# A change to a kernel

A Trainium2 kernel in raw Bass for eight cores. Each change is traced through the code before it is run; then its result is given, and at the end why.

## The inputs

From the reference program:

~~~python
kernel_name = 'mk_xattn_ffn_d1_seqx_r4_cef4a8'
~~~

The reference program's inputs, by name, type and shape, before any split over the cores:

~~~text
x: float32 [16, 256, 512]
ctx_2048: float32 [16, 256, 512]
L0_xattn_Wq: float32 [256, 256]
L0_xattn_bq: float32 [256]
L0_xattn_Wk: float32 [256, 256]
L0_xattn_bk: float32 [256]
L0_xattn_Wv: float32 [256, 256]
L0_xattn_bv: float32 [256]
L0_xattn_Wo: float32 [256, 256]
L0_xattn_bo: float32 [256]
L0_ffn_A: float32 [8, 64, 512]
L0_ffn_B: float32 [8, 512, 64]
L0_ffn_Wr: float32 [8, 512]
L0_ffn_br: float32 [8]
~~~

## The kernel

This version passes the check below. Parts that the changes do not touch are left out, as marked.

~~~python
from contextlib import ExitStack
import concourse.bass as bass
from concourse import mybir
F32 = mybir.dt.float32
F32R = mybir.dt.float32r
ALU = mybir.AluOpType
ACT = mybir.ActivationFunctionType
X_AXIS = mybir.AxisListType.X
P = 128
CORES = 8
ALL_BATCHES, C, T = 16, 256, 512
BATCHES = ALL_BATCHES // CORES
HEADS, KC = 16, 16
SCALE = float(KC) ** -0.5
E, R, D = 8, 64, 512
EPS = 1e-5
CH = C // P
DCH = D // P
QUADS = HEADS // 4
PIECES = T // P
STEPS = QUADS * PIECES
PAIR_LAG = 11
LAG = (PAIR_LAG + 1) // 2
UNITS = 4 * STEPS
S1_BANKS = 3
S2_BANKS = 3
TURN_EVERY = UNITS // QUADS
WARM_UPS = 3
PAIRS = HEADS // 2
HALF = P // 2
PARTS = 3
SPARE = 3
NORM = 14
QUAD_NORM = [0, 3, 7, 10]
ROUTE = 10
BLOCKS = T // 32
V_ROW = 3 * (KC + 1) + 32
BANK_TURNS = {
    "side": [("q1", 0), ("q1", 1), ("v0", 1), ("v1", 1), ("out0", 0), ("out1", 0), ("x_turn0", 0), ("x_turn1", 0),
             ("hidden0", 0), ("hidden_turn1", 0), ("y1", 0)],
    "s2_bank0": [("k0", 0), ("v0", 0), ("q0", 1), ("x_turn0", 1), ("hidden_turn0", 1)],
    "s2_bank1": [("q0", 0), ("v1", 0), ("x_turn1", 1), ("hidden_turn1", 1)],
    "s2_bank2": [("k1", 0), ("k0", 1), ("logits0", 1), ("y1_end", 1)],
    "s1_bank0": [("logits0", 0), ("hidden1", 0), ("y0", 0), ("y0", 1)],
    "pv_bank": [("k1", 1), ("logits1", 1)],
    "s1_bank1": [("max7", 0), ("out0", 1), ("hidden0", 1), ("y1", 1)],
    "s1_bank2": [("logits1", 0), ("hidden_turn0", 0), ("out1", 1), ("hidden1", 1)],
}
PROJECTIONS = [["k0", "q0", "k1", "q1"], ["k0", "q0", "k1", "q1"]]
STEPS_ALL = BATCHES * STEPS
PE_AT = {
    "value_first": [(0, 1), (1, 0)],
    "key0": [(1, 1), (1, 1), (2, 0), (2, 1)], "query0": [(3, 0), (3, 0), (3, 1), (4, 0)],
    "key1": [(4, 1), (4, 1), (5, 0), (5, 1)], "query1": [(6, 0), (7, 0), (8, 0), (9, 0)],
    "value_second": [(10 + n, 0) for n in range(8)],
    "out": [(24, 0), (24, 1), (25, 1), (26, 0)], "x_turn": [(28, 0), (29, 0)],
    "expert_in0": [(30, 0), (30, 0), (30, 1), (31, 0)],
}
ACT_AT = {
    "value_first": (1, 0), "k0": (2, 4), "q0": (4, 3), "k1": (6, 0), "q1": (9, 2),
    "split_router": (5, 3), "value_second": [(13, 2), (17, 2)], "split_a": [(10, 2), (11, 2)],
    "split_b": [(20, 2), (21, 2)], "x_turn": [(28, 2), (29, 2)],
}
DVE_AT = {
    "residual": [(25, 0), (26, 2)], "statistics2": [(25, 1), (26, 3)], "aggregate2": [(25, 3), (27, 1)],
    "x_turn": [(28, 3), (29, 3)],
    "turn": [(4 * n + 9, 3) for n in range(BATCHES * QUADS - 2)],
    "normalise": [(10, 3), (14, 3), (18, 3), (22, 3), (27, 0), (30, 3)],
    "turn_back": {(16, 1): 1, (23, 3): 3},
}
def s1_slot(unit):
    return unit + max(0, (unit - 2) // TURN_EVERY)
def turn_slot(n):
    return TURN_EVERY * (n + 1) + 2 + n
LAST_UNITS = BATCHES * UNITS - TURN_EVERY
TAIL_UNITS = 4 * STEPS_ALL - 2 * PAIR_LAG
def s2_places():
    places, free, last = [], [], {}
    for unit in range(BATCHES * UNITS):
        bank = unit % S2_BANKS if unit < LAST_UNITS else (unit - LAST_UNITS) % (S2_BANKS + 1)
        places.append(bank)
        free.append(last.get(bank))
        last[bank] = unit
    return places, free
S2_PLACE, S2_FREE = s2_places()
def stand_alone(eng, sem):
    eng.sem_inc(sem, 1)
def xattn_experts(nc, x, ctx_in, wq_t, wk_t, wv_t, wo_t, bq, bk, bv, bo, a_t, b_t, wr_t, br, out):
    with ExitStack() as stack:
        def sb(name, shape, dt=F32):
            return stack.enter_context(nc.sbuf_tensor(name, shape, dt))
        def bank(name):
            return stack.enter_context(nc.psum_tensor(name, [P, 512], F32))
        def sem(name):
            return stack.enter_context(nc.semaphore(name))
        def split(name, shape):
            return sb(f"{name}_hi", shape, F32R), sb(f"{name}_lo", shape, F32R)
        wq_raw = sb("wq_raw", [P, CH, C])
        wk_raw = sb("wk_raw", [P, CH, C])
        wq = sb("wq", [P, CH, C])
        wk = sb("wk", [P, CH, C])
        wv = sb("wv", [P, CH, C])
        wo = sb("wo", [P, CH, C])
# ... lines 104 to 123 left out
        k_stack = [sb(f"k_stack{b}", [P, PAIRS, T], F32R) for b in range(BATCHES)]
        neg_max = sb("neg_max", [P, QUADS, 2, 2 * PIECES])
        max_rows = sb("max_rows", [4 * PIECES, 2, P], F32R)
        probs = sb("probs", [P, 2, 4, T])
        v_plain = sb("v_plain", [P, PIECES, C])
        v_ones = sb("v_ones", [P, QUADS, PIECES, V_ROW])
        turned = sb("turned", [P, BLOCKS, 32])
        inv_sum = sb("inv_sum", [P, BLOCKS, 1])
# ... lines 132 to 165 left out
        banks.update((f"s2_bank{n}", one) for n, one in enumerate(s2_bank[:S2_BANKS]))
        bank_of = {turn: banks[name] for name, turns in BANK_TURNS.items() for turn in turns}
        for n in range(BATCHES * QUADS - 1):
            bank_of[f"max{n}", 0] = s1_bank[turn_slot(n) % S1_BANKS]
        first_weights_in = [sem(f"{name}_in") for name in ("wk", "wq", "wv")]
# ... lines 171 to 229 left out
        def quad_v(q):
            return v_ones[:, q, :, 0:4 * (KC + 1)].rearrange("p s (i k) -> p s i k", k=KC + 1)
# ... lines 232 to 236 left out
        def projected(name, batch):
            return batch * 4 + PROJECTIONS[batch].index(name) + 1
        block = stack.enter_context(nc.Block())
        @block.sync
        def _(sp):
            def load_x(b):
                for c in range(CH):
                    sp.dma_start(xn[b][:, c, :], x_view[b, :, c, :]).then_inc(x_in[b][c], 16)
            def load_ctx(b):
                sp.dma_start(ctx[b][:, :, :], ctx_view[b, :, :, :]).then_inc(ctx_in_sem[b], 16)
# ... lines 247 to 260 left out
            def stack_chunk(b, c):
                stack_rows(f"k{c}", b)
                stack_rows(f"q{c}", b)
            def stack_max(n):
                b, q = n // QUADS, n % QUADS
                for m, done in enumerate((max_hi_done, max_lo_done)):
                    sp.wait_ge(done, n + 1)
                    to = q_stack[b][SPARE + 32 * m:P:HALF, 2 * q:2 * q + 2, :]
                    sp.dma_start(to.bitcast(F32), max_rows[:, m, :].bitcast(F32)).then_inc(max_rows_in[q], 16)
            def store(b, t):
                sp.wait_ge(y_done, b * 2 + (t + 1))
                stand_alone(sp, passed)
                sp.dma_start(out_view[b, :, t, :], y_out[:, t, :]).then_inc(out_stored[t], 16)
            def store_end(half):
                sp.wait_ge(y_done, 4 + half)
                stand_alone(sp, passed)
                to = slice(T // 2 * half, T // 2 * half + T // 2)
                sp.dma_start(out_view[1, :, 1, to], y_out[:, 1, to]).then_inc(out_stored[1], 16)
            def load_bias(to, bias, done):
                for side, half in enumerate(bias.rearrange("(m a) c -> a m c", a=2)[a] for a in range(2)):
                    sp.dma_start(to[HALF * side:HALF * side + HALF, :], half).then_inc(done, 16)
# ... lines 282 to 290 left out
            def load_later_weights():
                for to, src in later_loads:
                    sp.dma_start(to, src).then_inc(later_weights_in, 16)
                sp.wait_ge(qk_ready, projected("q1", 0))
                sp.wait_ge(v_ready, 2)
                for half in range(2):
                    sp.dma_start(a_raw[half][:, :, :], a_t[:, 2 * half:2 * half + 2, :]).then_inc(a_in, 16)
            def load_b():
                sp.wait_ge(qk_ready, projected("q1", 1))
                sp.wait_ge(v_ready, 4)
                for half in range(2):
                    sp.dma_start(b_raw[half][:, :, :], b_t[:, 2 * half:2 * half + 2, :]).then_inc(b_in, 16)
            def load_x_again(b):
                for c in range(CH):
                    sp.wait_ge(stack_in[c], 2 * 96)
                sp.dma_start(x2[b], x_view[b, :, :, :]).then_inc(x_again_in[b], 16)
# ... lines 307 to 330 left out
        def _(pool):
# ... lines 332 to 344 left out
            def bias_v(b, q):
                pool.wait_ge(v_plain_done, b * 2 + 2)
                if b == 0 and q == 0:
                    pool.wait_ge(bv_in, 16)
                if b * STEPS + (4 * q + 4 - STEPS) > 0:
                    pool.wait_ge(pv_done, b * STEPS + (4 * q + 4 - STEPS))
                stand_alone(pool, passed)
                bias = bv_sb[:, 64 * q:64 * q + 64].rearrange("p (i k) -> p i k", k=KC)
                nc.gpsimd.tensor_tensor(
                    quad_v(q)[:, :, :, 0:KC], v_plain[:, :, 64 * q:64 * q + 64].rearrange("p s (i k) -> p s i k", k=KC),
                    bias.unsqueeze(1).to_broadcast([P, PIECES, 4, KC]), ALU.add).then_inc(v_ones_done, 1)
            def second_low(n):
                name = PROJECTIONS[1][n]
                hi, lo, c = *{"k": (k_hi, k_lo), "q": (q_hi, q_lo)}[name[0]], int(name[1])
                pool.wait_ge(qk_raw_done, n + 1)
                stand_alone(pool, passed)
                nc.gpsimd.tensor_tensor(lo[:, c, :], second_qk[n], hi[:, c, :], ALU.subtract).then_inc(qk_lo_done, 1)
            def normalise(batch, q):
                pool.wait_ge(norm_done, batch * NORM + (QUAD_NORM[q] + 2))
                stand_alone(pool, passed)
                half = slice(KC * (q % 2), KC * (q % 2) + KC)
                nc.gpsimd.tensor_tensor(normed[:, :, half], turned[:, :, 0:KC],
                                        inv_sum[:, :, :].to_broadcast([P, BLOCKS, KC]), ALU.mult).then_inc(norm_done, 1)
            def layernorm2(batch, c):
                pool.wait_ge(rstd2_done, batch * 2 + (c + 1))
                nc.gpsimd.tensor_scalar(xn2[:, c, :], x2[batch][:, c, :], mean_var2[:, c, 0:1], rstd2[:, c:c + 1],
                                        ALU.subtract, ALU.mult).then_inc(xn2_done, 1)
            def split_router():
                pool.wait_ge(weights_hi_done, 1)
                nc.gpsimd.tensor_tensor(wr_parts[1][:, :, :], wr_raw[:, :, :], wr_parts[0][:, :, :],
                                        ALU.subtract).then_inc(weights_lo_done, 1)
            def split_half(parts, raw, half, n):
                rows = slice(2 * half, 2 * half + 2)
                pool.wait_ge(weights_hi_done, n + 1)
                nc.gpsimd.tensor_tensor(parts[1][:, rows, :], raw[half][:, :, :], parts[0][:, rows, :],
                                        ALU.subtract).then_inc(weights_lo_done, 1)
            def root(b, stats, mean_var, var_eps, rstd, stats_sem, need, var_sem, var_count, rstd_sem):
                pool.wait_ge(stats_sem, need)
                stand_alone(pool, passed)
                nc.gpsimd.tensor_scalar(var_eps, mean_var, EPS, None, ALU.add).then_inc(var_sem, 1)
                pool.wait_ge(var_sem, var_count)
                nc.gpsimd.tensor_tensor(rstd, var_eps, minus_half[:, 0:rstd.shape[1]],
                                        ALU.pow).then_inc(rstd_sem, 1)
            def root1(batch):
                root(batch, stats1, mean_var1[:, :, 1], var_eps1[:, :], rstd1[:, :], stats1_done,
                     batch * 4 + 4, var1_done, batch + 1, rstd1_done)
            def set_shift1():
                nc.gpsimd.tensor_scalar(minus_mean1[:, :], mean_var1[:, :, 0], -1.0, None, ALU.mult).then_inc(shift1_done, 1)
                pool.wait_ge(rstd1_done, 2)
                pool.wait_ge(shift1_done, 1)
                nc.gpsimd.tensor_tensor(shift1[:, :], minus_mean1[:, :], rstd1[:, :], ALU.mult).then_inc(shift1_done, 1)
            nc.gpsimd.memset(q_stack[0][:, 4:8, :].bitcast(F32), 0.0).then_inc(q_stack_set[1], 1)
            root1(0)
            def root2(b, c):
                root(b, stats2, mean_var2[:, c:c + 1, 1], var_eps2[:, c:c + 1], rstd2[:, c:c + 1],
                     stats2_done, b * 4 + 2 * c + 2, var2_done, b * 2 + c + 1, rstd2_done)
# ... lines 401 to 416 left out
            bias_v(1, 2)
            normalise(0, 3)
            bias_v(1, 3)
            for c in range(CH):
                root2(0, c)
                layernorm2(0, c)
            normalise(1, 0)
            for c in range(CH):
                root2(1, c)
        @block.scalar
        def _(act):
            def exps(batch, step, i):
                act.wait_ge(s2_ready, batch * UNITS + (4 * step + i + 1))
                if i == 0:
                    if batch * STEPS + (step - 1) > 0:
                        act.wait_ge(pv_done, batch * STEPS + (step - 1))
                nc.scalar.activation(probs[:, step % 2, i ^ 1, :], s2_bank[S2_PLACE[batch * UNITS + 4 * step + i]][:, :], ACT.Exp,
                                     scale=SCALE).then_inc(exp_done, 1)
            def high_part(batch, name):
# ... lines 436 to 445 left out
            def v_out(batch, half):
                act.wait_ge(v_ready, batch * 2 + (half + 1))
                if batch * 4 > 0:
                    act.wait_ge(v_ones_done, batch * 4)
                nc.scalar.copy(v_plain[:, 2 * half:2 * half + 2, :].rearrange("p s c -> p (s c)"),
                               bank_of[f"v{half}", batch][:, :]).then_inc(v_plain_done, 1)
            def max_high(n):
                act.wait_ge(max_turned, n + 1)
                if n:
                    act.wait_ge(max_rows_in[(n - 1) % QUADS], 32 * ((n - 1) // QUADS + 1))
                nc.scalar.copy(max_rows[:, 0, :], bank_of[f"max{n}", 0][0:4 * PIECES, 0:P]).then_inc(max_hi_done, 1)
            def x_turn(batch, t):
                act.wait_ge(x_turned, batch * 2 + (t + 1))
                if batch > 0:
                    act.wait_ge(y_ready, t + 1)
                nc.scalar.copy(xn2_t_parts[0][:, t, :, :].rearrange("p d r -> p (d r)"),
                               bank_of[f"x_turn{t}", batch][:, :]).then_inc(xn2_t_hi_done, 1)
            def hidden_turn(batch, t):
                act.wait_ge(hidden_turned, batch * 2 + (t + 1))
                act.wait_ge(hidden_ready, batch * 2 + (t + 1))
                nc.scalar.copy(hidden_t_parts[0][:, t, :, :].rearrange("p d r -> p (d r)"),
                               bank_of[f"hidden_turn{t}", batch][:, :]).then_inc(hidden_t_hi_done, 1)
            def layernorm1(c):
                act.wait_ge(shift1_done, 2)
                nc.scalar.activation(xn[1][:, c, :], xn[1][:, c, :], ACT.Identity, bias=shift1[:, c:c + 1],
                                     scale=rstd1[:, c:c + 1]).then_inc(xn_done, 1)
            def pair_heads(to, raw, kc):
                nc.scalar.copy(to[:, kc, :].rearrange("p (c a m) -> p c a m", c=CH, a=2),
                               raw[:, kc, :].rearrange("p (c m a) -> p c a m", c=CH, a=2)).then_inc(weights_paired, 1)
            def fill_rows(to, value, done):
                wide = to.shape[1] * T
                act.wait_ge(ident_set, 4)
                nc.scalar.activation(to.rearrange("p h t -> p (h t)"), minus_half[:, 0:1].to_broadcast([P, wide]),
                                     ACT.Copy, bias=value, scale=0.0).then_inc(done, 1)
            def split_router():
                act.wait_ge(later_weights_in, 16 * len(later_loads))
                nc.scalar.copy(wr_parts[0][:, :, :], wr_raw[:, :, :]).then_inc(weights_hi_done, 1)
            def split_half(parts, raw, half, loaded):
                act.wait_ge(loaded, 32)
                nc.scalar.copy(parts[0][:, 2 * half:2 * half + 2, :], raw[half][:, :, :]).then_inc(weights_hi_done, 1)
            def logit_exp(batch, t):
                act.wait_ge(route_done, (batch * CH + t) * ROUTE + 3)
                nc.scalar.activation(exp_logit[:, t, :], below_top[:, t, :], ACT.Exp).then_inc(exp_logit_done, 1)
            def step(g):
                for i in range(5):
                    at = (g, i)
                    if at == ACT_AT["value_first"]:
                        v_out(0, 1)
                        fill_rows(q_stack[1][:, 4:8, :], 0.0, q_stack_set[CH])
                    for name in PROJECTIONS[1]:
                        if at == ACT_AT[name]:
                            high_part(1, name)
                    if at == ACT_AT["split_router"]:
                        split_router()
                    if at in ACT_AT["split_a"]:
                        split_half(a_parts, a_raw, ACT_AT["split_a"].index(at), a_in)
                    if at in ACT_AT["value_second"]:
                        v_out(1, ACT_AT["value_second"].index(at))
                    if at in ACT_AT["split_b"]:
                        split_half(b_parts, b_raw, ACT_AT["split_b"].index(at), b_in)
                    if at in ACT_AT["x_turn"]:
                        x_turn(0, ACT_AT["x_turn"].index(at))
                    if g % QUADS == 0 and g > 0 and i == 1:
                        max_high(g // QUADS - 1)
                    unit = 4 * g + i - 2 * PAIR_LAG
                    if i < 4 and unit >= 0:
                        exps(unit // UNITS, unit % UNITS // 4, unit % 4)
            def tail():
                max_high(BATCHES * QUADS - 1)
                for unit in range(TAIL_UNITS, BATCHES * UNITS):
                    exps(unit // UNITS, unit % UNITS // 4, unit % 4)
                    if unit == LAST_UNITS - 4:
                        logit_exp(0, 0)
                    if unit == LAST_UNITS - 1:
                        logit_exp(0, 1)
                hidden_turn(0, 1)
            fill_rows(q_stack[0][:, 0:4, :], 0.0, q_stack_set[0])
            for n, (to, raw) in enumerate(((wk, wk_raw), (wq, wq_raw))):
                act.wait_ge(first_weights_in[n], 16)
                for kc in range(CH):
                    pair_heads(to, raw, kc)
            act.wait_ge(bk_in, 32)
            high_part(0, "k0")
            act.wait_ge(bq_in, 32)
            for name in PROJECTIONS[0][1:]:
                high_part(0, name)
            v_out(0, 0)
            for c in range(CH):
                fill_rows(k_stack[1][:, 4 * c:4 * c + 4, :], 1.0, k_stack_set[CH])
                layernorm1(c)
            fill_rows(q_stack[1][:, 0:4, :], 0.0, q_stack_set[CH])
            for g in range(STEPS_ALL):
                step(g)
            tail()
            for t in range(CH):
                x_turn(1, t)
            for t in range(CH):
                logit_exp(1, t)
                hidden_turn(1, t)
        @block.vector
        def _(dve):
            def set_keys(c):
                nc.vector.memset(k_stack[0][:, 4 * c:4 * c + 4, :].bitcast(F32), 1.0).then_inc(k_stack_set[c], 1)
            def row_max(batch, q, piece, i):
                unit = batch * UNITS + 16 * q + 4 * piece + i
                dve.wait_ge(s1_ready, unit + 1)
                nc.vector.tensor_reduce(neg_max[:, q, i % 2, PIECES * (i // 2) + piece:PIECES * (i // 2) + piece + 1],
                                        s1_bank[s1_slot(unit) % S1_BANKS][:, :], X_AXIS, ALU.max,
                                        negate=True).then_inc(max_done, 1)
            def max_low(n):
                dve.wait_ge(max_hi_done, n + 1)
                nc.vector.tensor_tensor(max_rows[:, 1, :], bank_of[f"max{n}", 0][0:4 * PIECES, 0:P], max_rows[:, 0, :],
                                        ALU.subtract).then_inc(max_lo_done, 1)
            def low_part(name):
                chunk = int(name[1])
                hi, lo, bias = {"k": (k_hi, k_lo, bk_sb), "q": (q_hi, q_lo, bq_sb)}[name[0]]
                dve.wait_ge(qk_hi_done, projected(name, 0))
                nc.vector.scalar_tensor_tensor(
                    out=lo[:, chunk, :], in0=bank_of[name, 0][:, :], scalar=bias[:, chunk:chunk + 1],
                    in1=hi[:, chunk, :], op0=ALU.add, op1=ALU.subtract).then_inc(qk_lo_done, 1)
            def turn_quad(batch, q):
                first = batch * NORM + QUAD_NORM[q]
                if first > 0:
                    dve.wait_ge(norm_done, first)
                dve.wait_ge(pv_done, batch * STEPS + (4 * q + 4))
                nc.vector.transpose(turned[:, :, :].rearrange("p n k -> p (n k)"),
                                    pv_bank[:, :]).then_inc(norm_done, 1)
            def normalise(batch, q):
                first = batch * NORM + QUAD_NORM[q]
                dve.wait_ge(norm_done, first + 1)
                nc.vector.reciprocal(inv_sum[:, :, :], turned[:, :, KC:KC + 1]).then_inc(norm_done, 1)
                if batch == 0 or q == 0:
                    return
                dve.wait_ge(norm_done, first + 2)
                half = slice(KC * (q % 2), KC * (q % 2) + KC)
                nc.vector.tensor_tensor(normed[:, :, half], turned[:, :, 0:KC],
                                        inv_sum[:, :, :].to_broadcast([P, BLOCKS, KC]),
                                        ALU.mult).then_inc(norm_done, 1)
            def turn_back(batch, q):
                dve.wait_ge(norm_done, batch * NORM + (QUAD_NORM[q] + 3))
                if batch > 0:
                    dve.wait_ge(out_ready, batch * 2)
                nc.vector.transpose(heads[q // 2][:, :], normed[:, :, :].rearrange("p n k -> p (n k)")).then_inc(norm_done, 1)
            def hidden_high():
                dve.wait_ge(hidden_turned, 1)
                dve.wait_ge(hidden_ready, 1)
                nc.vector.tensor_copy(hidden_t_parts[0][:, 0, :, :].rearrange("p d r -> p (d r)"),
                                      bank_of["hidden_turn0", 0][:, :]).then_inc(hidden_t_hi_done, 1)
            def turned_low(batch, parts, name, t, need_sem, need, done):
                dve.wait_ge(need_sem, need)
                hi, lo = (part[:, t, :, :].rearrange("p d r -> p (d r)") for part in parts)
                nc.vector.tensor_tensor(lo, bank_of[f"{name}{t}", batch][:, :], hi, ALU.subtract).then_inc(done, 1)
            def statistics(c, source, stats, done):
                nc.vector.bn_stats(stats[:, c, :], source[:, c, :]).then_inc(done, 1)
            def mean_variance(batch, c, stats, mean_var, done, need):
                dve.wait_ge(done, batch * 4 + need)
                stand_alone(dve, passed)
                nc.vector.bn_aggr(mean_var[:, c, :], stats[:, c, :]).then_inc(done, 1)
            def scale_rows(c, to, source, mean_var, rstd, done):
                nc.vector.tensor_scalar(to[:, c, :], source[:, c, :], mean_var[:, c, 0:1], rstd[:, c:c + 1],
                                        ALU.subtract, ALU.mult).then_inc(done, 1)
            def statistics1(batch, c):
                dve.wait_ge(x_in[batch][c], 16)
                statistics(c, xn[batch], stats1, stats1_done)
            def layernorm1(c):
                dve.wait_ge(rstd1_done, 1)
                scale_rows(c, xn[0], xn[0], mean_var1, rstd1, xn_done)
            def residual(batch, c):
                dve.wait_ge(out_ready, batch * 2 + (c + 1))
                dve.wait_ge(later_weights_in, 16 * len(later_loads))
                dve.wait_ge(x_again_in[batch], 16)
                nc.vector.scalar_tensor_tensor(
                    out=x2[batch][:, c, :], in0=bank_of[f"out{c}", batch][:, :], scalar=bo_sb[:, c:c + 1],
                    in1=x2[batch][:, c, :], op0=ALU.add, op1=ALU.add).then_inc(x2_done, 1)
            def statistics2(batch, c):
                dve.wait_ge(x2_done, batch * 2 + (c + 1))
                statistics(c, x2[batch], stats2, stats2_done)
            def layernorm2(batch, c):
                dve.wait_ge(rstd2_done, batch * 2 + (c + 1))
                scale_rows(c, xn2, x2[batch], mean_var2, rstd2, xn2_done)
            def route_start(batch, t):
                n = (batch * CH + t) * ROUTE
                wide = [P, E]
                dve.wait_ge(logits_ready, batch * CH + (t + 1))
                nc.vector.tensor_tensor(logit[:, t, :], bank_of[f"logits{t}", batch][:, 0:E], br_sb[:, :],
                                        ALU.add).then_inc(route_done, 1)
                dve.wait_ge(route_done, n + 1)
                nc.vector.tensor_reduce(top[:, t, :], logit[:, t, :], X_AXIS, ALU.max).then_inc(route_done, 1)
                dve.wait_ge(route_done, n + 2)
                nc.vector.tensor_tensor(below_top[:, t, :], logit[:, t, :], top[:, t, :].to_broadcast(wide),
                                        ALU.subtract).then_inc(route_done, 1)
                nc.vector.tensor_tensor(is_top[:, t, :], logit[:, t, :], top[:, t, :].to_broadcast(wide),
                                        ALU.is_equal).then_inc(route_done, 1)
                dve.wait_ge(route_done, n + 4)
                nc.vector.tensor_tensor(top_rank[:, t, :], is_top[:, t, :], rank[:, t, :],
                                        ALU.mult).then_inc(route_done, 1)
                dve.wait_ge(route_done, n + 5)
                nc.vector.tensor_reduce(best_rank[:, t, :], top_rank[:, t, :], X_AXIS,
                                        ALU.max).then_inc(route_done, 1)
                dve.wait_ge(route_done, n + 6)
                nc.vector.tensor_tensor(chosen[:, t, :], top_rank[:, t, :], best_rank[:, t, :].to_broadcast(wide),
                                        ALU.is_equal).then_inc(route_done, 1)
            def route_gate(batch, t):
                n = (batch * CH + t) * ROUTE
                dve.wait_ge(exp_logit_done, batch * CH + (t + 1))
                nc.vector.tensor_reduce(exp_sum[:, t, :], exp_logit[:, t, :], X_AXIS,
                                        ALU.add).then_inc(route_done, 1)
                dve.wait_ge(route_done, n + 8)
                nc.vector.reciprocal(weight[:, t, :], exp_sum[:, t, :]).then_inc(route_done, 1)
                dve.wait_ge(route_done, n + 9)
                nc.vector.scalar_tensor_tensor(
                    out=gate[:, t, :], in0=chosen[:, t, :], scalar=1.0 / R, in1=weight[:, t, :].to_broadcast([P, E]),
                    op0=ALU.mult, op1=ALU.mult).then_inc(route_done, 1)
            def gate_hidden(batch, t):
                dve.wait_ge(route_done, (batch * CH + (t + 1)) * ROUTE)
                dve.wait_ge(hidden_ready, batch * 2 + (t + 1))
                nc.vector.tensor_tensor(
                    hidden[:, t, :].rearrange("p (e r) -> p e r", e=E),
                    bank_of[f"hidden{t}", batch][:, :].rearrange("p (e r) -> p e r", e=E),
                    gate[:, t, :].unsqueeze(2).to_broadcast([P, E, R]), ALU.mult).then_inc(hidden_done, 1)
            def result(batch, t):
                dve.wait_ge(y_ready, batch * 2 + (t + 1))
                if batch > 0:
                    dve.wait_ge(out_stored[t], batch * 16)
                nc.vector.tensor_tensor(y_out[:, t, :], bank_of[f"y{t}", batch][:, :], x2[batch][:, t, :],
                                        ALU.add).then_inc(y_done, 1)
            def result_end():
                for half in range(2):
                    dve.wait_ge(y_ready, 4 + half)
                    if half == 0:
                        dve.wait_ge(out_stored[1], 16)
                    to = slice(T // 2 * half, T // 2 * half + T // 2)
                    nc.vector.tensor_tensor(y_out[:, 1, to], bank_of[("y1", "y1_end")[half], 1][:, to], x2[1][:, 1, to],
                                            ALU.add).then_inc(y_done, 1)
            def step(g):
                for i in range(4):
                    at = (g, i)
                    row_max(g // STEPS, g % STEPS // PIECES, g % PIECES, i)
                    if g % QUADS == 0 and g > 0 and i == 1:
                        max_low(g // QUADS - 1)
                    if at in DVE_AT["normalise"]:
                        n = DVE_AT["normalise"].index(at)
                        normalise(n // QUADS, n % QUADS)
                    if at in DVE_AT["turn_back"]:
                        n = DVE_AT["turn_back"][at]
                        turn_back(n // QUADS, n % QUADS)
                    if at in DVE_AT["residual"]:
                        residual(0, DVE_AT["residual"].index(at))
                    if at in DVE_AT["statistics2"]:
                        statistics2(0, DVE_AT["statistics2"].index(at))
                    if at in DVE_AT["aggregate2"]:
                        c = DVE_AT["aggregate2"].index(at)
                        mean_variance(0, c, stats2, mean_var2, stats2_done, 2 * c + 1)
                    if at in DVE_AT["x_turn"]:
                        t = DVE_AT["x_turn"].index(at)
                        turned_low(0, xn2_t_parts, "x_turn", t, xn2_t_hi_done, t + 1, xn2_t_lo_done)
                    if at in DVE_AT["turn"]:
                        n = DVE_AT["turn"].index(at)
                        turn_quad(n // QUADS, n % QUADS)
            def tail():
                max_low(BATCHES * QUADS - 1)
                route_start(0, 0)
                turn_back(1, 1)
                route_gate(0, 0)
                gate_hidden(0, 0)
                route_start(0, 1)
                turn_quad(1, 2)
                route_gate(0, 1)
                normalise(1, 2)
                hidden_high()
                turned_low(0, hidden_t_parts, "hidden_turn", 0, hidden_t_hi_done, 1, hidden_t_lo_done)
                gate_hidden(0, 1)
            def finish():
                turn_quad(1, 3)
                normalise(1, 3)
                turn_back(1, 3)
                turned_low(0, hidden_t_parts, "hidden_turn", 1, hidden_t_hi_done, 2, hidden_t_lo_done)
                residual(1, 0)
                statistics2(1, 0)
                mean_variance(1, 0, stats2, mean_var2, stats2_done, 1)
                residual(1, 1)
                layernorm2(1, 0)
                statistics2(1, 1)
                mean_variance(1, 1, stats2, mean_var2, stats2_done, 3)
                result(0, 0)
                turned_low(1, xn2_t_parts, "x_turn", 0, xn2_t_hi_done, 3, xn2_t_lo_done)
                layernorm2(1, 1)
                result(0, 1)
                turned_low(1, xn2_t_parts, "x_turn", 1, xn2_t_hi_done, 4, xn2_t_lo_done)
                for t in range(CH):
                    route_start(1, t)
                    route_gate(1, t)
                    if t == 0:
                        gate_hidden(1, 0)
                turned_low(1, hidden_t_parts, "hidden_turn", 0, hidden_t_hi_done, 3, hidden_t_lo_done)
                gate_hidden(1, 1)
                turned_low(1, hidden_t_parts, "hidden_turn", 1, hidden_t_hi_done, 4, hidden_t_lo_done)
                result(1, 0)
                result_end()
# ... lines 745 to 751 left out
            set_keys(1)
            low_part("k0")
            low_part("q0")
            statistics1(1, 0)
            low_part("k1")
            statistics1(1, 1)
            for c in range(CH):
                mean_variance(1, c, stats1, mean_var1, stats1_done, 2 + c)
            low_part("q1")
            for g in range(STEPS_ALL):
                step(g)
            tail()
            finish()
        @block.tensor
        def _(pe):
            def operands(batch, s, i):
                q, piece = s // PIECES, s % PIECES
                rows, pair = slice(HALF * (i % 2), HALF * (i % 2) + HALF), 2 * q + i // 2
                return q_stack[batch][rows, pair, :], k_stack[batch][rows, pair, :], slice(P * piece, P * piece + P)
            def wait_for_slot(slot):
                last = slot - S1_BANKS
                turns = max(0, (last - 1) // (TURN_EVERY + 1))
                if turns and last == turn_slot(turns - 1):
                    pe.wait_ge(max_lo_done, turns)
                elif last >= 0:
                    pe.wait_ge(max_done, last - turns + 1)
            def scores_for_max(batch, s, i):
                q = s // PIECES
                if s % PIECES == 0 and i == 0:
                    if s % (2 * PIECES) == 0:
                        pe.wait_ge(stack_in[q // 2], batch * 96 + 96)
                slot = s1_slot(batch * UNITS + 4 * s + i)
                queries, keys, rows = operands(batch, s, i)
                wait_for_slot(slot)
                nc.tensor.matmul(s1_bank[slot % S1_BANKS][:, :], queries[:, rows], keys,
                                 start=True, stop=True).then_inc(s1_ready, 1)
            def scores_less_max(batch, s, i):
                q = s // PIECES
                if s % PIECES == 0 and i == 0:
                    pe.wait_ge(max_rows_in[q], batch * 32 + 32)
                    if batch == 0 and q == 0:
                        pe.wait_ge(v_plain_done, 2)
                        pe.wait_ge(qk_raw_done, 2)
                unit = batch * UNITS + 4 * s + i
                queries, keys, rows = operands(batch, s, i ^ 1)
                if S2_FREE[unit] is not None:
                    pe.wait_ge(exp_done, S2_FREE[unit] + 1)
                elif S2_PLACE[unit] == S2_BANKS:
                    pe.wait_ge(max_lo_done, BATCHES * QUADS)
                nc.tensor.matmul(s2_bank[S2_PLACE[unit]][:, :], keys[:, rows], queries,
                                 start=True, stop=True).then_inc(s2_ready, 1)
            def probs_times_v(batch, s):
                q, piece = s // PIECES, s % PIECES
                if piece == 0:
                    pe.wait_ge(v_ones_done, batch * 4 + (q + 1))
                    last = QUAD_NORM[q - 1] if q else QUAD_NORM[QUADS - 1] - NORM
                    if batch * NORM + (last + 1) > 0:
                        pe.wait_ge(norm_done, batch * NORM + (last + 1))
                    else:
                        pe.wait_ge(qk_raw_done, 3)
                pe.wait_ge(exp_done, batch * UNITS + (4 * s + 4))
                for i in range(4):
                    last = nc.tensor.matmul(pv_bank[32 * i:32 * i + 32, :], v_ones[:, q, piece, (KC + 1) * i:(KC + 1) * i + 32],
                                            probs[:, s % 2, i, :], start=piece == 0, stop=piece == PIECES - 1)
                last.then_inc(pv_done, 1)
# ... lines 817 to 834 left out
            def wait_for_bank(name, batch):
                if (name, batch) in bank_free:
                    pe.wait_ge(*bank_free[name, batch])
            def products(chunks):
                return [(part, other, chunk) for part, other in ((0, 0), (0, 1), (1, 0)) for chunk in range(chunks)]
            def project(name, batch, weights, source, c, kc, columns):
                last = nc.tensor.matmul(bank_of[name, batch][:, columns], weights[:, kc, P * c:P * c + P],
                                        source[batch][:, kc, columns], start=kc == 0, stop=kc == CH - 1)
                if kc == CH - 1 and columns.stop == T:
                    last.then_inc(qk_ready, 1)
            def key(batch, c, kc, columns):
                if kc == 0 and columns.start == 0:
                    wait_for_bank(f"k{c}", batch)
                    pe.wait_ge(ctx_in_sem[batch], 16)
                if batch == 0:
                    pe.wait_ge(weights_paired, kc + 1)
                project(f"k{c}", batch, wk, ctx, c, kc, columns)
            def query(batch, c, kc, columns):
                if kc == 0 and columns.start == 0:
                    wait_for_bank(f"q{c}", batch)
                    pe.wait_ge(xn_done, batch * 2 + 2)
                if batch == 0:
                    pe.wait_ge(weights_paired, CH + kc + 1)
                project(f"q{c}", batch, wq, xn, c, kc, columns)
            def value(batch, half, n, chunks):
# ... lines 860 to 867 left out
                if n == 1 and chunks[-1] == CH - 1:
                    last.then_inc(v_ready, 1)
            def output(batch, c, kc):
                if kc == 0:
                    wait_for_bank(f"out{c}", batch)
                    pe.wait_ge(later_weights_in, 16 * len(later_loads))
                pe.wait_ge(norm_done, batch * NORM + (QUAD_NORM[2 * kc + 1] + 4))
                last = nc.tensor.matmul(bank_of[f"out{c}", batch][:, :], wo[:, kc, P * c:P * c + P],
                                        heads[kc][:, :], start=kc == 0, stop=kc == 1)
                if kc == 1:
                    last.then_inc(out_ready, 1)
            def turn_max(n):
                if n < BATCHES * QUADS - 1:
                    wait_for_slot(turn_slot(n))
                else:
                    wait_for_bank(f"max{n}", 0)
                pe.wait_ge(max_done, TURN_EVERY * (n + 1))
                nc.tensor.matmul(bank_of[f"max{n}", 0][0:4 * PIECES, 0:P],
                                 neg_max[:, n % QUADS, :, :].rearrange("p a k -> p (a k)"),
                                 ident[:, :], start=True, stop=True).then_inc(max_turned, 1)
            def turn_x(batch, t):
                wait_for_bank(f"x_turn{t}", batch)
                pe.wait_ge(xn2_done, batch * 2 + (t + 1))
                for d in range(DCH):
                    last = nc.tensor.transpose(bank_of[f"x_turn{t}", batch][:, P * d:P * d + P],
                                               xn2[:, t, P * d:P * d + P], ident[:, :])
                last.then_inc(x_turned, 1)
            def router(batch, t):
                wait_for_bank(f"logits{t}", batch)
                pe.wait_ge(weights_lo_done, 1)
                pe.wait_ge(xn2_t_lo_done, batch * 2 + (t + 1))
                for n in range(12):
                    part, w_part, d = products(DCH)[n]
                    last = nc.tensor.matmul(bank_of[f"logits{t}", batch][:, 0:E], xn2_t_parts[part][:, t, d, :],
                                            wr_parts[w_part][:, d, :], start=n == 0, stop=n == 11)
                last.then_inc(logits_ready, 1)
            def expert_in(batch, t, unit):
                if unit == 0:
                    wait_for_bank(f"hidden{t}", batch)
                    pe.wait_ge(weights_lo_done, 3)
                    pe.wait_ge(xn2_t_hi_done, batch * 2 + (t + 1))
                for n in range(3 * unit, 3 * unit + 3):
                    if n == 2 * DCH:
                        pe.wait_ge(xn2_t_lo_done, batch * 2 + (t + 1))
                    part, a_part, d = products(DCH)[n]
                    last = nc.tensor.matmul(bank_of[f"hidden{t}", batch][:, :], xn2_t_parts[part][:, t, d, :],
                                            a_parts[a_part][:, d, :], start=n == 0, stop=n == 11)
                if unit == 3:
                    last.then_inc(hidden_ready, 1)
            def turn_hidden(batch, t):
                wait_for_bank(f"hidden_turn{t}", batch)
                pe.wait_ge(hidden_done, batch * 2 + (t + 1))
                for d in range(DCH):
                    last = nc.tensor.transpose(bank_of[f"hidden_turn{t}", batch][:, P * d:P * d + P],
                                               hidden[:, t, P * d:P * d + P], ident[:, :])
                last.then_inc(hidden_turned, 1)
            def expert_out(batch, t, unit):
                if unit == 0:
                    wait_for_bank(f"y{t}", batch)
                    pe.wait_ge(weights_lo_done, 5)
                    pe.wait_ge(hidden_t_hi_done, batch * 2 + (t + 1))
                for n in range(2 * unit, 2 * unit + 2):
                    if n == 2 * DCH:
                        pe.wait_ge(hidden_t_lo_done, batch * 2 + (t + 1))
                    part, b_part, d = products(DCH)[n]
                    last = nc.tensor.matmul(bank_of[f"y{t}", batch][:, :], hidden_t_parts[part][:, t, d, :],
                                            b_parts[b_part][:, d, :], start=n == 0, stop=n == 11)
                if unit == 5:
                    last.then_inc(y_ready, 1)
# ... lines 937 to 942 left out
                for n in range(12):
                    part, b_part, d = products(DCH)[n]
                    last = nc.tensor.matmul(bank_of[name, 1][:, to], hidden_t_parts[part][:, 1, d, :],
                                            b_parts[b_part][:, d, to], start=n == 0, stop=n == 11)
                last.then_inc(y_ready, 1)
            def beside(g, half):
                at = (g, half)
                if g % QUADS == 0 and g > 0 and half == 0:
                    turn_max(g // QUADS - 1)
                for n in range(2):
                    if at == PE_AT["value_first"][n]:
                        value(0, 1, n, range(CH))
                for c in range(CH):
                    for n in range(2 * CH):
                        columns = slice(T // 2 * (n // CH), T // 2 * (n // CH) + T // 2)
                        if at == PE_AT[f"key{c}"][n]:
                            key(1, c, n % CH, columns)
                        if at == PE_AT[f"query{c}"][n]:
                            query(1, c, n % CH, columns)
                for n in range(8):
                    if at == PE_AT["value_second"][n]:
                        value(1, n // 4, n // 2 % 2, [n % 2])
                for n in range(4):
                    if at == PE_AT["out"][n]:
                        output(0, n // 2, n % 2)
                if at in PE_AT["x_turn"]:
                    turn_x(0, PE_AT["x_turn"].index(at))
                for unit in range(4):
                    if at == PE_AT["expert_in0"][unit]:
                        expert_in(0, 0, unit)
            def step(g):
                for half in range(2):
                    for i in range(2 * half, 2 * half + 2):
                        scores_for_max(g // STEPS, g % STEPS, i)
                        if 4 * g + i >= 2 * PAIR_LAG:
                            less_max(4 * g + i - 2 * PAIR_LAG)
                    if half == 1 and g >= LAG:
                        probs_times_v((g - LAG) // STEPS, (g - LAG) % STEPS)
                    beside(g, half)
            def less_max(unit):
                scores_less_max(unit // UNITS, unit % UNITS // 4, unit % 4)
            def tail():
                units = iter(range(TAIL_UNITS, BATCHES * UNITS))
                def next_less_max(count):
                    for _ in range(count):
                        less_max(next(units))
                next_less_max(2)
                turn_max(BATCHES * QUADS - 1)
                router(0, 0)
                next_less_max(2)
                probs_times_v(1, 10)
                next_less_max(2)
                router(0, 1)
                expert_in(0, 1, 0)
                probs_times_v(1, 11)
                next_less_max(4)
                expert_in(0, 1, 1)
                turn_hidden(0, 0)
                next_less_max(2)
                probs_times_v(1, 12)
                next_less_max(2)
                expert_in(0, 1, 2)
                next_less_max(2)
                probs_times_v(1, 13)
                next_less_max(2)
                expert_in(0, 1, 3)
                next_less_max(2)
                probs_times_v(1, 14)
                next_less_max(2)
                output(1, 1, 0)
                expert_out(0, 0, 0)
                probs_times_v(1, 15)
            def finish():
                output(1, 0, 0)
                turn_hidden(0, 1)
                for unit in range(1, 3):
                    expert_out(0, 0, unit)
                for c in range(CH):
                    output(1, c, 1)
                for unit in range(3, 6):
                    expert_out(0, 0, unit)
                for unit in range(3):
                    expert_out(0, 1, unit)
                turn_x(1, 0)
                for unit in range(3, 6):
                    expert_out(0, 1, unit)
                expert_in(1, 0, 0)
                turn_x(1, 1)
                router(1, 0)
                for unit in range(1, 4):
                    expert_in(1, 0, unit)
                expert_in(1, 1, 0)
                router(1, 1)
                turn_hidden(1, 0)
                for unit in range(1, 4):
                    expert_in(1, 1, unit)
                for unit in range(3):
                    expert_out(1, 0, unit)
                turn_hidden(1, 1)
                for unit in range(3, 6):
                    expert_out(1, 0, unit)
                expert_out_end(0)
                expert_out_end(1)
# ... lines 1046 to 1054 left out
            for n in range(2):
                value(0, 0, n, range(CH))
            for g in range(STEPS_ALL):
                step(g)
            tail()
            finish()
def kernel(**inputs):
# ... lines 1062 to 1066 left out
    def columns(w):
        return w.reshape(w.shape[0], -1, P).transpose(2, 1, 0)
    def by_chunk(w):
        return w.reshape(CH, HEADS // CH, KC, -1).transpose(0, 2, 1, 3).reshape(HEADS * KC, -1)
    def chunks(v):
        return v.reshape(CH, P).transpose(1, 0)
# ... lines 1073 to 1090 left out
    args = [nc.dram_tensor(name, v.shape, mybir.dt.from_np(v.dtype), kind="ExternalInput").ap()
            for name, v in in_maps[0].items()]
    args.append(nc.dram_tensor("out_dram", (BATCHES, C, T), F32, kind="ExternalOutput").ap())
# ... lines 1094 to 1097 left out
~~~

## The check

Each version is built for the chip and then run in the instruction-level simulator with its race detector on. The run must end, and the outputs must be finite and agree with the reference within bounds. A version can fail by a data race, a semaphore race, a deadlock, NaN or inf, wrong values, a read of memory that it has not written, or a refusal by the build. The simulator fills memory that was never written with NaN and refuses most reads of bytes that still belong to an earlier tile.

## Change 1, to the kernel above

~~~diff
--- before.py
+++ after.py
@@ -19,8 +19,7 @@
 QUADS = HEADS // 4
 PIECES = T // P
 STEPS = QUADS * PIECES
-PAIR_LAG = 11
-LAG = (PAIR_LAG + 1) // 2
+LAG = 6
 UNITS = 4 * STEPS
 S1_BANKS = 3
 S2_BANKS = 3
@@ -51,29 +50,29 @@
 PE_AT = {
     "value_first": [(0, 1), (1, 0)],
     "key0": [(1, 1), (1, 1), (2, 0), (2, 1)], "query0": [(3, 0), (3, 0), (3, 1), (4, 0)],
-    "key1": [(4, 1), (4, 1), (5, 0), (5, 1)], "query1": [(6, 0), (7, 0), (8, 0), (9, 0)],
-    "value_second": [(10 + n, 0) for n in range(8)],
-    "out": [(24, 0), (24, 1), (25, 1), (26, 0)], "x_turn": [(28, 0), (29, 0)],
-    "expert_in0": [(30, 0), (30, 0), (30, 1), (31, 0)],
+    "key1": [(4, 1), (4, 1), (5, 0), (5, 1)], "query1": [(6, 0), (6, 1), (7, 1), (8, 1)],
+    "value_second": [(9 + n, 1) for n in range(8)],
+    "out": [(24, 1), (25, 0), (26, 0), (26, 1)], "x_turn": [(28, 1), (29, 1)],
+    "expert_in0": [(30, 0), (30, 0), (31, 0)],
 }
 ACT_AT = {
-    "value_first": (1, 0), "k0": (2, 4), "q0": (4, 3), "k1": (6, 0), "q1": (9, 2),
-    "split_router": (5, 3), "value_second": [(13, 2), (17, 2)], "split_a": [(10, 2), (11, 2)],
-    "split_b": [(20, 2), (21, 2)], "x_turn": [(28, 2), (29, 2)],
+    "value_first": (1, 0), "k0": (2, 4), "q0": (4, 3), "k1": (6, 0), "q1": (8, 4),
+    "split_router": (5, 3), "value_second": [(12, 4), (16, 4)], "split_a": [(9, 4), (10, 4)],
+    "split_b": [(20, 1), (21, 1)], "x_turn": [(29, 0), (30, 0)],
 }
 DVE_AT = {
-    "residual": [(25, 0), (26, 2)], "statistics2": [(25, 1), (26, 3)], "aggregate2": [(25, 3), (27, 1)],
-    "x_turn": [(28, 3), (29, 3)],
-    "turn": [(4 * n + 9, 3) for n in range(BATCHES * QUADS - 2)],
-    "normalise": [(10, 3), (14, 3), (18, 3), (22, 3), (27, 0), (30, 3)],
-    "turn_back": {(16, 1): 1, (23, 3): 3},
+    "residual": [(25, 2), (27, 0)], "statistics2": [(25, 3), (27, 1)], "aggregate2": [(26, 1), (27, 3)],
+    "x_turn": [(29, 1), (30, 1)],
+    "turn": [(4 * n + 10, 1) for n in range(BATCHES * QUADS - 2)],
+    "normalise": [(11, 1), (15, 1), (19, 1), (23, 1), (27, 2), (31, 1)],
+    "turn_back": {(16, 3): 1, (24, 1): 3},
 }
 def s1_slot(unit):
     return unit + max(0, (unit - 2) // TURN_EVERY)
 def turn_slot(n):
     return TURN_EVERY * (n + 1) + 2 + n
 LAST_UNITS = BATCHES * UNITS - TURN_EVERY
-TAIL_UNITS = 4 * STEPS_ALL - 2 * PAIR_LAG
+TAIL_UNITS = 4 * (STEPS_ALL - LAG)
 def s2_places():
     places, free, last = [], [], {}
     for unit in range(BATCHES * UNITS):
@@ -505,14 +504,14 @@
                         split_half(b_parts, b_raw, ACT_AT["split_b"].index(at), b_in)
                     if at in ACT_AT["x_turn"]:
                         x_turn(0, ACT_AT["x_turn"].index(at))
-                    if g % QUADS == 0 and g > 0 and i == 1:
+                    if g % QUADS == 0 and g > 0 and i == 2:
                         max_high(g // QUADS - 1)
-                    unit = 4 * g + i - 2 * PAIR_LAG
-                    if i < 4 and unit >= 0:
-                        exps(unit // UNITS, unit % UNITS // 4, unit % 4)
+                    if i < 4 and g >= LAG:
+                        exps((g - LAG) // STEPS, (g - LAG) % STEPS, i)
             def tail():
-                max_high(BATCHES * QUADS - 1)
                 for unit in range(TAIL_UNITS, BATCHES * UNITS):
+                    if unit == TAIL_UNITS + 1:
+                        max_high(BATCHES * QUADS - 1)
                     exps(unit // UNITS, unit % UNITS // 4, unit % 4)
                     if unit == LAST_UNITS - 4:
                         logit_exp(0, 0)
@@ -708,10 +707,10 @@
                 turn_back(1, 1)
                 route_gate(0, 0)
                 gate_hidden(0, 0)
+                turn_quad(1, 2)
                 route_start(0, 1)
-                turn_quad(1, 2)
+                normalise(1, 2)
                 route_gate(0, 1)
-                normalise(1, 2)
                 hidden_high()
                 turned_low(0, hidden_t_parts, "hidden_turn", 0, hidden_t_hi_done, 1, hidden_t_lo_done)
                 gate_hidden(0, 1)
@@ -967,49 +966,47 @@
                         output(0, n // 2, n % 2)
                 if at in PE_AT["x_turn"]:
                     turn_x(0, PE_AT["x_turn"].index(at))
-                for unit in range(4):
+                for unit in range(3):
                     if at == PE_AT["expert_in0"][unit]:
                         expert_in(0, 0, unit)
             def step(g):
                 for half in range(2):
                     for i in range(2 * half, 2 * half + 2):
                         scores_for_max(g // STEPS, g % STEPS, i)
-                        if 4 * g + i >= 2 * PAIR_LAG:
-                            less_max(4 * g + i - 2 * PAIR_LAG)
-                    if half == 1 and g >= LAG:
-                        probs_times_v((g - LAG) // STEPS, (g - LAG) % STEPS)
+                        if g >= LAG:
+                            scores_less_max((g - LAG) // STEPS, (g - LAG) % STEPS, i)
+                    if half == 0 and g > LAG:
+                        probs_times_v((g - LAG - 1) // STEPS, (g - LAG - 1) % STEPS)
                     beside(g, half)
-            def less_max(unit):
-                scores_less_max(unit // UNITS, unit % UNITS // 4, unit % 4)
             def tail():
                 units = iter(range(TAIL_UNITS, BATCHES * UNITS))
                 def next_less_max(count):
                     for _ in range(count):
-                        less_max(next(units))
+                        unit = next(units)
+                        scores_less_max(unit // UNITS, unit % UNITS // 4, unit % 4)
                 next_less_max(2)
+                expert_in(0, 0, 3)
                 turn_max(BATCHES * QUADS - 1)
+                next_less_max(2)
+                probs_times_v(1, 9)
                 router(0, 0)
                 next_less_max(2)
                 probs_times_v(1, 10)
                 next_less_max(2)
                 router(0, 1)
-                expert_in(0, 1, 0)
+                for unit in range(2):
+                    expert_in(0, 1, unit)
                 probs_times_v(1, 11)
                 next_less_max(4)
-                expert_in(0, 1, 1)
                 turn_hidden(0, 0)
-                next_less_max(2)
+                expert_in(0, 1, 2)
                 probs_times_v(1, 12)
-                next_less_max(2)
-                expert_in(0, 1, 2)
-                next_less_max(2)
+                next_less_max(4)
+                expert_in(0, 1, 3)
                 probs_times_v(1, 13)
-                next_less_max(2)
-                expert_in(0, 1, 3)
-                next_less_max(2)
+                next_less_max(4)
+                output(1, 1, 0)
                 probs_times_v(1, 14)
-                next_less_max(2)
-                output(1, 1, 0)
                 expert_out(0, 0, 0)
                 probs_times_v(1, 15)
             def finish():
~~~

### Trace

1. The hunks in order.
- Constants: `PAIR_LAG` goes and `LAG = 6` stays as a literal. The lag of the second scores becomes 24 units instead of 22.
- `PE_AT`, `ACT_AT`, `DVE_AT`: placements move by about half a step. `expert_in0` has three entries instead of four.
- `TAIL_UNITS = 4 * (STEPS_ALL - LAG)`.
- ACT `step`: `max_high` moves from i == 1 to i == 2, and `exps` runs for `g >= LAG`. ACT `tail`: `max_high(7)` moves to just before the second tail unit.
- DVE `tail`: `turn_quad(1, 2)` goes before `route_start(0, 1)`, and `normalise(1, 2)` before `route_gate(0, 1)`.
- PE `step`: `scores_less_max` follows the step. `probs_times_v` moves to half 0, for step g - 7.
- PE `tail`: `expert_in(0, 0, 3)` and `probs_times_v(1, 9)` are added, and the `next_less_max` calls are regrouped.

2. Constants by hand. HEADS 16 gives QUADS 4, and T 512 gives PIECES 4. So STEPS is 16, UNITS 64, STEPS_ALL 32, and there are 128 units over both batches. The old `TAIL_UNITS` was 128 - 22 = 106. The new one is 4 * 26 = 104. LAST_UNITS is 112.

3. Does the main loop hand over to the tail at unit 104? At g = 6 PE issues `scores_less_max(0, 0, i)`, units 0 to 3. At g = 31 it is global step 25, units 100 to 103. ACT runs `exps((g - LAG) // STEPS, (g - LAG) % STEPS, i)`, the same units. Both hand over at 104. `probs_times_v` at g = 7 takes step 0, and at g = 31 step 24, which is (1, 8). The tail therefore starts properly at (1, 9).

4. Can the steady loop block? At step g, `exps` with i == 0 waits for `pv_done` at S - 1 with S = g - 6, which means pv(S - 2) = pv(g - 8), issued in PE step g - 1. PE's pv(g - 7) in half 0 waits for `exp_done` 4(g - 7) + 4, all from ACT step g - 1. Each new scores unit reuses bank unit % 3 and waits for the exp of unit - 3. At g = 20, pv(13) waits for exp_done 56, and units 56 to 59 wait for exps 53 to 56. Exp 56 needs pv_done 13, given at g = 19. The loop runs.

5. Does `max_high` at i == 2 starve `max_low` at i == 1? At g = 4 PE issues the units with i = 0 and 1, then `turn_max(0)` in half 0. In its step 4 ACT has no exps before `max_high(0)`, and at g = 8 only exps 8 and 9, whose scores PE has already issued. DVE's `max_low` waits for `max_hi_done`. PE's half 1 slots need only `row_max` (g, 0) and (g, 1), which precede `max_low`. The slot after them waits for `max_lo_done` in the next step. This closes.

6. Is the quad chain still in order? `turn_quad(0, 0)` at (10, 1) waits for pv_done 4, and pv(3) is issued at g = 10, half 0. pv(4) at g = 11 waits for norm_done 1, given by that turn. For quad 3, the turn is at (22, 1), the reciprocal at (23, 1) and the turn back at (24, 1), which brings norm_done to 14. `output(0, 0, 1)` at (25, 0) waits for exactly 14. The turn of (1, 0) at (26, 1) also waits for 14. Ordered.

7. Residual and second layernorm. `output` c = 0 ends at (25, 0) and the residual is at (25, 2); c = 1 ends at (26, 1) and its residual is at (27, 0). The statistics run at (25, 3) and (27, 1), the aggregates at (26, 1) and (27, 3), giving stats2_done 4. PE turns x at (28, 1) and (29, 1); ACT copies at (29, 0) and (30, 0); DVE takes the low part at (29, 1) and (30, 1). Each consumer follows its producer. The bank waits go through `bank_free`, whose lines are left out.

8. Batch 1 projections: q1 ends at PE (8, 1), and ACT's `high_part` is at (8, 4). The value pieces run from (9, 1) to (16, 1), and the copies at (12, 4) and (16, 4) follow pieces 4 and 8. `high_part` and `value` are partly left out. No printed wait is inverted.

9. DVE tail: does `turn_quad(1, 2)` before `route_start(0, 1)` close a cycle? It waits for pv_done 28, given by pv(1, 11), which needs exp_done 112. ACT does exps 111 before `logit_exp(0, 1)`, the instruction that waits for `route_start(0, 1)`. Nothing before exp 111 needs that route. No cycle here.

10. ACT tail: `max_high(7)` before exp 105 waits for max_turned 8. PE issues units 104 and 105, `expert_in(0, 0, 3)`, then `turn_max(7)`. Unit 107 needs only exp 104. This closes.

11. Does PE's regrouped tail issue all 24 units from 104 to 127? In the order written:
- `next_less_max(2)`: 104, 105.
- `next_less_max(2)` before pv(1, 9): 106, 107.
- `next_less_max(2)` before pv(1, 10): 108, 109.
- `next_less_max(2)` before `router(0, 1)`: 110, 111.
- `next_less_max(4)` after pv(1, 11): 112 to 115.
- `next_less_max(4)` after pv(1, 12): 116 to 119.
- `next_less_max(4)` after pv(1, 13): 120 to 123.

After pv(1, 14) come only `expert_out(0, 0, 0)` and `probs_times_v(1, 15)`. The sum is 20. In the old tail the counts were 2, 2, 2, 4 and six more twos, which is 22, the full 106 to 127. The last two-unit call, after pv(1, 14), was removed, and no four-unit call takes its place.

12. Could the missing units come from elsewhere? `units` is a local iterator, and leaving it unfinished raises nothing at build. `finish` contains no `scores_less_max`. The main loop stops at 103. So units 124 to 127 are never issued and `s2_ready` ends at 124.

13. The consequences. pv(1, 14) waits for 64 + 56 + 4 = 124 exps, which is met. `probs_times_v(1, 15)` does `pe.wait_ge(exp_done, batch * UNITS + (4 * s + 4))` = 64 + 60 + 4 = 128. ACT's tail loop is `range(TAIL_UNITS, BATCHES * UNITS)`, and its `exps` for unit 124 waits for `s2_ready` 64 + 60 + 0 + 1 = 125. Only `scores_less_max` increments `s2_ready`, and no call remains. ACT stays at 125 with exp_done at 124, and PE stays at 128. DVE's `turn_quad(1, 3)` waits for pv_done 32 and also stops.

14. Weighing. Steps 3 to 10 show no earlier fault in the printed lines, and the left-out lines cannot supply a unit to an iterator local to `tail`. The stall holds on every schedule. The Trainium skill's page on debugging hangs lists an unsatisfiable semaphore wait as a usual cause, and that is the shape here. The forecast is a deadlock near the end, with PE at `exp_done` 128 and ACT at `s2_ready` 125.

Verdict before the run: it deadlocks (chance of passing: 2 in 100).

### Result

The version deadlocked.

~~~text
DeadlockException: Deadlock detected!
simulate(): machine quiescent with 24 timeline(s) still parked — deadlock:
  Core 0: ACT is stuck at I-685 (EventSemaphore, just before kernel.py:432): s2_ready (Sem139) is 124 and must be >= 125. Everything found on this core that adds to it has run; PE I-2098 (Matmult, kernel.py:800) is the last in program order.
  Core 0: SP is stuck at I-165 (EventSemaphore, just before kernel.py:272): y_done (Sem165) is 0 and must be >= 1. DVE I-1169 (TensorTensor, kernel.py:669) would add 1, but comes 17 instructions after I-1138, where DVE is stuck; 4 more instructions would add to it.
  Core 0: PL is stuck at I-299 (EventSemaphore, just before kernel.py:383): stats2_done (Sem170) is 4 and must be >= 6. DVE I
~~~

## Trying a fix

Steps 11 to 13 found this fault. Core 0's ACT line has `s2_ready` at 124 where unit 124 needs 125, with no increment left; PE's matmul I-2098 was the last. The repair must issue units 124 to 127 before `probs_times_v(1, 15)`; after `probs_times_v(1, 14)` keeps the regrouping.

~~~diff
--- before.py
+++ after.py
@@ -1008,4 +1008,5 @@
                 output(1, 1, 0)
                 probs_times_v(1, 14)
+                next_less_max(4)
                 expert_out(0, 0, 0)
                 probs_times_v(1, 15)
~~~

The calls now sum to 24, so `s2_ready` and `exp_done` reach 128. Units 124 to 127 reuse the banks of units 120 to 123, whose exps need at most `pv_done` 29; exp 124 needs 30, given by `probs_times_v(1, 13)`. No cycle appears. The remaining risk is a race or a wrong bank wait in `finish`, hidden by the stall, and in the left-out `bank_free` lines; it seems small because `finish` is unchanged. Chance of passing: 90 in 100.

The patched version passed the check.

The run confirms that the stall is gone: the 24 units are issued, and no race in `finish` or fault in a bank wait showed. The patch cures the fault and undoes no line of the change. The four units go out only after `probs_times_v(1, 14)` has waited for `exp_done` 124; in front of it was another place, since exp 124 needs only `pv_done` 30. The patched version was not run on a chip.

## Why change 1 failed

The rule comes from the code: an iterator left unfinished raises nothing, and a wait above the total of its increments never ends. Before the change the two sides matched: the tail's calls drew 22 units, and both PE and ACT ran `range(TAIL_UNITS, BATCHES * UNITS)` from 106.

A chip would hang too (not run), on the same unsatisfiable wait that step 14 takes from the skill's page on hangs.

The trace in hindsight. The cause was reached before the run. Steps 11 to 13 decided it, and their counts hold when recounted. The message confirms the ACT wait, and Pool's `stats2_done` 4 agrees with step 7 and with a stall before `statistics2(1, 0)`. PE at `exp_done` 128 and DVE at `turn_quad(1, 3)` follow from the printed waits, though the message names neither. Step 7 left the bank waits to `bank_free`, and step 8 left `high_part` and `value`, none printed in full. The pass of the patched version, which keeps those placements, settles them for the check only. No second fault showed.

To carry over. When a change moves the hand-over between a steady loop and a hand-written tail, add up every count the tail draws from its iterator and compare the sum with the length of the new range and with the consumer's loop on the other engine.
